# Moving the evacuation of the per-step segment sums from PSUM to SBUF out of `add_up` into a separate deferred call

A Trainium2 kernel in Tile, reviewed for correctness before it was run.

## The reference

~~~python
import numpy as np
import jax
import jax.numpy as jnp
def _softmax(x, axis=-1):
    return jax.nn.softmax(x, axis=axis)
def _gelu(x):
    return jax.nn.gelu(x, approximate=True)
def _silu(x):
    return jax.nn.silu(x)
def _sigmoid(x):
    return jax.nn.sigmoid(x)
def _layernorm(x, axis=-1, eps=1e-05):
    m = jnp.mean(x, axis=axis, keepdims=True)
    v = jnp.var(x, axis=axis, keepdims=True)
    return (x - m) / jnp.sqrt(v + eps)
def _scatter_add(tgt, idx, src, axis=0):
    return tgt.at[idx].add(src)
def _segment_sum(src, seg, n):
    return jax.ops.segment_sum(src, seg, n)
kernel_name = 'mk_gnn_resnorm_d1_gnn_r8_b42399'
def setup_inputs(seed: int=0):
    np.random.seed(seed)
    _w = jnp.asarray
    def _rec_inputs():
        import jax
        import jax.numpy as jnp
        _gk = jax.random.key(seed)
        x = -0.000202 + 1 * jax.random.normal(jax.random.fold_in(_gk, 1), (12500, 128), jnp.float32)
        _s = jax.random.randint(jax.random.fold_in(_gk, 2), (200000,), 0, 12500, jnp.int32)
        _d = jax.random.randint(jax.random.fold_in(_gk, 3), (200000,), 0, 12500, jnp.int32)
        _loop = jnp.arange(12500, dtype=jnp.int32)
        src = jnp.concatenate([_s, _d, _loop])
        dst = jnp.concatenate([_d, _s, _loop])
        _o = jnp.argsort(dst, stable=True)
        src = src[_o]
        dst = dst[_o]
        return (x, src, dst)
    x, src, dst = _rec_inputs()
    def _L0_gnn_setup():
        import jax, jax.numpy as jnp
        import numpy as np
        N_NODES = 6250
        N_EDGES = 100000
        IN_FEAT = 128
        OUT_FEAT = 128
        key = jax.random.key(seed)
        ks = jax.random.split(key, 9)
        s = 1.0 / np.sqrt(IN_FEAT)
        return {'x': jax.random.normal(ks[0], (N_NODES, IN_FEAT), dtype=jnp.float32), 'src': jax.random.randint(ks[1], (N_EDGES,), 0, N_NODES), 'dst': jax.random.randint(ks[2], (N_EDGES,), 0, N_NODES), 'W1': jax.random.uniform(ks[3], (IN_FEAT, OUT_FEAT), jnp.float32, -s, s), 'b1': jax.random.uniform(ks[4], (OUT_FEAT,), jnp.float32, -s, s), 'W2': jax.random.uniform(ks[5], (OUT_FEAT, 1), jnp.float32, -s, s), 'b2': jax.random.uniform(ks[6], (1,), jnp.float32, -s, s), 'W4': jax.random.uniform(ks[7], (IN_FEAT, OUT_FEAT), jnp.float32, -s, s), 'b4': jax.random.uniform(ks[8], (OUT_FEAT,), jnp.float32, -s, s)}
    _L0_gnn_all = _L0_gnn_setup()
    _L0_gnn_in = {k: v for k, v in _L0_gnn_all.items() if k in ('W1', 'b1', 'W2', 'b2', 'W4', 'b4')}
    del _L0_gnn_all
    return {'x': x, 'src': src, 'dst': dst, 'L0_gnn_W1': _L0_gnn_in['W1'], 'L0_gnn_b1': _L0_gnn_in['b1'], 'L0_gnn_W2': _L0_gnn_in['W2'], 'L0_gnn_b2': _L0_gnn_in['b2'], 'L0_gnn_W4': _L0_gnn_in['W4'], 'L0_gnn_b4': _L0_gnn_in['b4']}
def reference(x, src, dst, L0_gnn_W1, L0_gnn_b1, L0_gnn_W2, L0_gnn_b2, L0_gnn_W4, L0_gnn_b4):
    import jax
    import jax.numpy as jnp
    def _L0_gnn_ref(x, src, dst, W1, b1, W2, b2, W4, b4):
        import jax, jax.numpy as jnp
        import numpy as np
        N_NODES = 6250
        N_EDGES = 100000
        IN_FEAT = 128
        OUT_FEAT = 128
        n_nodes = x.shape[0]
        theta = x[dst] - x[src]
        w = jax.nn.sigmoid(jax.nn.relu(theta @ W1 + b1) @ W2 + b2)
        w_theta = w * theta
        agg = jax.ops.segment_sum(w_theta, dst, num_segments=n_nodes)
        indeg = jax.ops.segment_sum(jnp.ones((dst.shape[0], 1), x.dtype), dst, num_segments=n_nodes)
        return agg + indeg * (x @ W4 + b4)
    x = _layernorm(x + _L0_gnn_ref(x, src, dst, L0_gnn_W1, L0_gnn_b1, L0_gnn_W2, L0_gnn_b2, L0_gnn_W4, L0_gnn_b4), axis=-1)
    return x
_drawn_inputs = setup_inputs
def setup_inputs(seed=0):
    import zlib
    import numpy as np
    out = dict(_drawn_inputs(seed))
    spreads = {}
    factors = {'L0_gnn_b1': 26.638}
    for name, (base, spread) in spreads.items():
        noise = np.random.default_rng([zlib.crc32(name.encode()), seed]).standard_normal(out[name].shape)
        drawn = base * np.exp(spread * noise) if base else spread * noise
        out[name] = jnp.asarray(drawn.astype(out[name].dtype))
    for name, factor in factors.items():
        out[name] = (out[name] * factor).astype(out[name].dtype)
    return out
~~~

## The kernel before

This version passed the check below.

Parts that the change does not touch are left out, as marked.

~~~python
from contextlib import ExitStack, contextmanager
import concourse.bass as bass
import concourse.tile as tile
from concourse import mybir
from concourse.bass import IndirectOffsetOnAxis, ds
from concourse.masks import make_identity
from concourse._compat import with_exitstack
F32 = mybir.dt.float32
BF16 = mybir.dt.bfloat16
F16 = mybir.dt.float16
I32 = mybir.dt.int32
U16 = mybir.dt.uint16
AF = mybir.ActivationFunctionType
OP = mybir.AluOpType
AX = mybir.AxisListType
SP = mybir.EngineType.SP
IN_ORDER = {mybir.EngineType.PE, mybir.EngineType.DVE, mybir.EngineType.Activation}
P = 128
D = 128
K = 8
J = K // 2
KV = 4
BE = K * P
SUB = 2
SW = 56
HALF = 64
AW = 130
ZW = 2 * AW
G = 4
TC = 8
TG = 7
NZ = 6
NW = 4
AHEAD = 4
LEAD = 3
LB = 5
NH = 8
NX = NH // 2
FIRST = P // K
MORE = 10
PLAIN = FIRST + MORE
HS = 16
HR = 40
HT = 2
HB = 8
HX = HB + SUB
RG = 4
HK = HR * HS
HQ = HK // P
HOT = P * HT
LEADS = (0, 1, 2, 2, 3, 4, 5, 6, 6, 7)
NU = 4
BP = J * P
RW = BP + HK
NO = 3
NY = 3
W0 = 4
LISTS = 2
S2 = P // LISTS
CE = 1656
HL = CE // LISTS
WL = HL + 1
BL = BE // LISTS
BPL = BL // 2
HE = HS // LISTS
HKL = HR * HE
BIG = 1 << 14
AREA = 1 << 14
TOP = (1 << 23) + 63 * AREA
MOVES = 9
LOW = 9
UNIT = 2.0 ** -23
REL = HOT << LOW
NOT = P
EPS = 1e-5
# ... lines 76 to 89 left out
):
    nc = tc.nc
    N = x.shape[0]
    E = src.shape[0]
    E1 = PLAIN * BE
    NS = PLAIN - (E1 - E) // CE
    NF = PLAIN + (E - E1) // CE
    TAIL = E - E1 - (NF - PLAIN) * CE
    NK = NS // SUB
    JT = -(-TAIL // (2 * P))
# ... lines 100 to 104 left out
    n0 = len(chunks) * P * TC
    while n0 < N:
        t = max(1, (N - n0) // P)
        p_ = min(P, (N - n0) // t)
        chunks.append((n0, p_, t))
        n0 += p_ * t
    const = ctx.enter_context(tc.tile_pool(name="const", bufs=1))
    dram = ctx.enter_context(tc.tile_pool(name="dram", bufs=1, space=bass.MemoryType.DRAM))
    z = dram.tile([N, 2 * D], F32, name="z")
    u_d = dram.tile([N, D], F32, name="u_d")
    ep = ctx.enter_context(tc.tile_pool(name="edges", bufs=1))
    pp = ctx.enter_context(tc.tile_pool(name="placed", bufs=2))
    sets = [(s0, min(S2, NS - s0), min(S2, NF - s0)) for s0 in range(PLAIN, NS, S2)]
    placed = {0: (const.tile([P, K, PLAIN], I32, name="src0"),
                  const.tile([P, K, PLAIN], BF16, name="rel0"), None)}
# ... lines 120 to 127 left out
    def load(i):
        s0, n, full = sets[i]
        es = ep.tile([P, WL], I32, name="es")
        ed = ep.tile([P, WL], I32, name="ed")
        dp = ep.tile([P, 1], I32, name="dp")
# ... lines 133 to 150 left out
    of_buf = const.tile([P, HT * RG * HB * HS], F32, name="of")
    tabs = const.tile([P, HR, HT, D], F32, name="tabs")
# ... lines 153 to 171 left out
    wts = const.tile([P, 2, D], F32, name="wts")
# ... lines 173 to 177 left out
    wni = const.tile([P, 2, D], F32, name="wni")
# ... lines 179 to 182 left out
    for name, v in (("w2_r", W2), ("b4_r", b4)):
        rows[name] = const.tile([P, D], F32, name=name)
# ... lines 185 to 187 left out
    w2_c = const.tile([P, 1], F32, name="w2_c")
    nc.sync.dma_start(w2_c, W2)
    b2_c = const.tile([P, 1], F32, name="b2_c")
# ... lines 191 to 194 left out
    ident_b = const.tile([P, P], BF16, name="ident_b")
    iota_row = const.tile([P, P], F32, name="iota_row")
    nc.gpsimd.iota(iota_row, pattern=[[1, P]], base=0, channel_multiplier=0,
                   allow_small_or_imprecise_dtypes=True)
    iota_p = const.tile([P, 1], F32, name="iota_p")
    nc.gpsimd.iota(iota_p, pattern=[[0, 1]], base=0, channel_multiplier=1,
                   allow_small_or_imprecise_dtypes=True)
    lag = const.tile([P, HALF], F32, name="lag")
# ... lines 203 to 217 left out
    places = const.tile([P, 1 << LOW], I32, name="places")
    nc.gpsimd.iota(places, pattern=[[1, 1 << LOW]], base=0, channel_multiplier=0)
    nc.vector.tensor_scalar(places, places, 1 << 29, None, op0=OP.bitwise_or)
    eps_c = const.tile([P, 1], F32, name="eps_c")
    nc.vector.memset(eps_c, EPS)
    ones_r = const.tile([1, P], F32, name="ones_r")
    nc.vector.memset(ones_r, 1.0)
    cps = ctx.enter_context(tc.tile_pool(name="ps_c", bufs=1, space=bass.MemoryType.PSUM))
    fix = cps.tile([P, 512], F32, name="fix")
# ... lines 227 to 230 left out
    own_f = const.tile([P, D], F32, name="own_f")
    gate = fix[:, 2 * P - 2 * K:2 * P].rearrange("p (i k) -> p i k", k=K)
    w2_f = w2_r.rearrange("p (o m) -> p o m", o=1)
    oh_all = const.tile([P, NO * RW], F32, name="oh")
    assert NO * BE <= NO * RW
    at_first = const.tile([P, PLAIN // SUB], F32, name="at_first")
    y2_buf = [const.tile([P, D], F32, name=f"y2{i}") for i in range(2 * NY)]
# ... lines 238 to 241 left out
    away = const.tile([P, 1], F32, name="away")
    mine = const.tile([P, 1], F32, name="mine")
    def constants():
        nc.vector.tensor_copy(ident_b, ident)
        nc.vector.tensor_scalar_mul(wneg, wts[:, 0, :], -1.0)
        nc.scalar.activation(fix[:, :HALF], iota_row[:, :HALF], AF.Copy)
        nc.scalar.activation(w2_b, w2_r, AF.Copy)
        half = const.tile([P, 1], F32, name="half")
        nc.vector.tensor_scalar(half, iota_p, float(HALF), -float(HALF), op0=OP.is_ge, op1=OP.mult)
# ... lines 251 to 256 left out
        nodes = const.tile([P, HT], F32, name="nodes")
        node_c = const.tile([P, 1], F32, name="node_c")
        nc.vector.tensor_scalar(node_c, iota_p, float(HT), None, op0=OP.mult)
        nc.vector.tensor_scalar(nodes, iota_row[:, :HT], node_c, -1.0, op0=OP.add, op1=OP.mult)
        most = const.tile([P, 1], F32, name="most")
        nc.vector.memset(most, float(SW + HKL))
        return nodes, most
    xw_buf = [const.tile([P, D], F32, name=f"xw{i}") for i in range(5)]
    u_buf = [const.tile([P, D], F32, name=f"u{i}") for i in range(3)]
    for t in xw_buf + u_buf:
        nc.vector.memset(t, 0.0)
    wxh_buf = [const.tile([P, HQ, AW], F32, name=f"wxh{i}") for i in range(3)]
# ... lines 269 to 271 left out
    xT_all = const.tile([P, HX, HK], F32, name="xT")
# ... lines 273 to 279 left out
    hot_src = const.tile([P, NU, RG * HB * HS], F16, name="hot_src")
    hots = {}
    zbuf = [const.tile([P, K, ZW], F32, name=f"zbuf{i}") for i in range(NZ)]
# ... lines 283 to 297 left out
    stage = [t[:, :, :2 * D] for t in zbuf[NX:]]
    stage.append(xT_flat[:, HX * HK - 2 * BE:].rearrange("p (k d) -> p k d", k=K))
    assert late_at + NS <= HX * HK - 2 * BE
    for i in range(NX, NZ):
# ... lines 302 to 304 left out
    def gather(s, eighth=None, behind=None):
# ... lines 306 to 309 left out
        for k in ks:
            if gathers:
                rest = nc.gpsimd.engine_nop()
                tc.add_manual_dep(
                    rest.ins, gathers[-1].ins.name,
                    mybir.DependencyInfo(mybir.DependencyClass.NoSync, mybir.DependencyReason.DATA),
                    reason="between two gathers")
                gathers.append(rest)
            ins = nc.gpsimd.indirect_dma_start(
                out=rows_of(s)[:, k, :], out_offset=None, in_=z if s >= NH else x,
# ... lines 320 to 322 left out
            if s < NH and 0 <= at < len(table_steps):
                waits.append((table_steps[at], mybir.DependencyClass.Sync))
            if behind is not None:
                waits.append((behind, mybir.DependencyClass.Sync))
            for other, kind in waits:
                tc.add_manual_dep(
                    ins.ins, other.ins.name,
                    mybir.DependencyInfo(kind, mybir.DependencyReason.DATA), reason="gathers' pace")
            gathers.append(ins)
    base_f = early(NS)[0:1, :]
    first_c = xT_flat[:, late_at:late_at + NS]
    first_b = const.tile([1, NS], I32, name="first_b")
    step_c = const.tile([P, NK], F32, name="step_c")
    nc.vector.memset(step_c[:, 0:1], 0.0)
    NB = 12
    bad = const.tile([P, 8 + NB * len(sets)], F32, name="bad")
    nc.vector.memset(bad, 0.0)
    def bases(c0, c1, ps):
# ... lines 341 to 344 left out
        pb = ps.tile([P, P * G], F32, name="pxa")[:, :c1 - c0]
# ... lines 346 to 373 left out
    def first_turned(t, ps):
        n = t.shape[0]
        f = turn_f[:n]
        nc.scalar.activation(f, t, AF.Copy)
        pt = ps.tile([P, P * G], F32, name="pxa")[:, :n]
        nc.tensor.transpose(pt, f, ident[:n, :n])
        return pt.rearrange("p (s k) -> p k s", k=K)
    def place_first_src(s0, m, ps, t):
        return nc.scalar.activation(placed[0][0][:, :, s0:s0 + m], first_turned(t, ps), AF.Copy)
    def place_first_dst(s0, m, ps, t):
        pt = first_turned(t, ps)
# ... lines 385 to 388 left out
        nc.vector.tensor_tensor(o, pt, spread_k(first_c), op=OP.subtract)
        nc.scalar.activation(placed[0][1][:, :, s0:s0 + m], o, AF.Copy)
        check(o, SW)
    def place(i, scratch, es, ed, dp):
# ... lines 393 to 397 left out
        c = ep.tile([P, 24], F32, name="col")
# ... lines 399 to 408 left out
        t = ep.tile([P, WL], F32, name="et")
        nc.scalar.activation(t[:, :HL], ed[:, :HL], AF.Identity, scale=float(BIG), bias=c[:, 0:1])
        left = ep.tile([P, WL], F32, name="ew")
# ... lines 412 to 416 left out
        C = -(-HL // 2)
        for j in range(2):
            at = slice(j * C, min(j * C + C, HL))
            m = at.stop - at.start
            step = ep.tile([P, C], F32, name="st")[:, :m]
            v.tensor_sub(step, ed[:, at.start + 1:at.stop + 1], ed[:, at])
            q = ep.tile([P, P * G], F32, name="eq")[:, :m]
# ... lines 424 to 434 left out
        key = ep.tile([P, WL], F32, name="ed")
# ... lines 436 to 447 left out
        was = ep.tile([P, WL], F32, name="es")
        v.tensor_scalar(was.bitcast(I32), turn, (HR - 1) << 23, None, op0=OP.bitwise_xor)
        yield "k"
        tops = ep.tile([P, WL], F32, name="ed")[:, :HKL].rearrange("p (r e) -> p r e", e=HE)
# ... lines 452 to 462 left out
        free = ep.tile([P, WL], F32, name="ew")
# ... lines 464 to 467 left out
        hd = ep.tile([P, P * G], F32, name="eq").bitcast(BF16)
# ... lines 469 to 480 left out
        hrel = pp.tile([P, S2, HQ], BF16, name="hrel")
        for q0 in range(0, HQ, G):
# ... lines 483 to 488 left out
            for at in (slice(h * S2, (h + 1) * S2) for h in range(LISTS)):
                nc.scalar.activation(hrel[at, :, q0:q0 + n_q].rearrange("p j q -> p q j"), pt[at, :, at],
                                     AF.Copy)
        hot_s = dram.tile([HR // RG, S2, LISTS, RG * HE], F16, name=f"hot_s{i}")
        rows_d = dram.tile([S2, RW], BF16, name=f"off_d{i}")
# ... lines 494 to 501 left out
        w = ep.tile([P, WL], I32, name="ed")
        NC = 4
        C = -(-WL // NC)
        assert 3 * C <= WL - HKL // 2 and 2 * HKL <= WL - HKL // 2
        for j in range(NC):
            at = slice(j * C, min(j * C + C, WL))
            m = at.stop - at.start
            pw = ep.tile([P, 2 * C + 1], F32, name="sc")
# ... lines 510 to 544 left out
        for r in range(MOVES):
            m = 1 << r
            u = ep.tile([P, WL], I32, name="ew" if r % 2 else "et")
            bit = ep.tile([P, WL], I32, name="ed" if r else "ew")
# ... lines 549 to 553 left out
        to = ep.tile([P, WL], I32, name="ed")[:, :BL]
# ... lines 555 to 557 left out
        off = ep.tile([P, P * G], F32, name="eq").bitcast(BF16)[:, :BPL]
# ... lines 559 to 562 left out
        t = ep.tile([P, WL], F32, name="ew")
        nc.scalar.activation(t[:, :BPL], to[:, :, 0], AF.Identity, bias=c[:, 1:2])
        v.tensor_scalar(t[:, BPL:BL], to[:, :, 1], float(NOT), None, op0=OP.is_ge)
        src_i = pp.tile([P, K, S2], I32, name="src_i")
        rel = pp.tile([P, K, S2], BF16, name="rel")
        low = ep.tile([P, WL], I32, name="es")[:, :BL]
        v.tensor_scalar(low, w[:, :BL], BIG - 1, None, op0=OP.bitwise_and)
        f = low.bitcast(F32)
        nc.scalar.activation(f, low, AF.Copy)
        ends = f.rearrange("p (e h) -> p h e", h=2)
        for e, to in ((ends, src_i), (t[:, :BL].rearrange("p (h e) -> p h e", h=2), rel)):
# ... lines 574 to 579 left out
            for h in range(2):
                nc.scalar.activation(
                    to[:, h], pt[:, h].rearrange("p k (l s) -> p l k s", l=LISTS), AF.Copy)
        placed[s0] = src_i, rel, rows_d
    with tc.manual_schedule(engines={SP}), tc.tile_pool(name="work", bufs=2) as wp, tc.tile_pool(
        name="ps_y", bufs=2, space=bass.MemoryType.PSUM
    ) as ps_y, tc.tile_pool(
        name="ps_l", bufs=1, space=bass.MemoryType.PSUM
    ) as ps_l:
        parts, blocks = {}, {}
        batch = []
        ready = []
        xTs = []
        def next_xT():
            xTs.append(xT_buf[len(xTs) % len(xT_buf)])
            return xTs[-1]
        turn_y = [0]
        def y_tile():
# ... lines 598 to 600 left out
            return ps_y.tile([P, G, D], F32, name="y")
        def bank(name="pxa"):
            return ps_l.tile([P, P * G], F32, name=name)
# ... lines 604 to 609 left out
        def table_chunk(c, xt):
# ... lines 611 to 613 left out
            for g0 in range(0, m, G):
# ... lines 615 to 617 left out
                for j in range(g):
                    pe = nc.tensor.transpose(px[:, j, :np_], xt[:np_, g0 + j, :], ident[:np_, :np_])
                table_steps.append(pe)
                xT = next_xT()
                nc.scalar.activation(xT[:, :g, :np_], px[:, :g, :np_], AF.Copy)
                py = y_tile()[:np_, :g]
                pu = ps_l.tile([P, G, D], F32, name="pd")[:np_, :g]
# ... lines 625 to 631 left out
                for j in range(g):
                    pe = nc.tensor.matmul(pu[:, j, :], xT[:, j, :np_], wts[:, 1, :],
                                          start=False, stop=j == g - 1)
                table_steps.append(pe)
                nc.scalar.activation(zt[:np_, at, :D], py, AF.Copy)
                nc.scalar.activation(us[:np_, at, :], pu, AF.Copy)
            act = nc.scalar.activation(zt[:np_, :m, D:], xt[:np_, :m, :], AF.Copy)
            for to, t in ((z, zt), (u_d, us)):
                nc.sync.dma_start(
# ... lines 641 to 648 left out
        def load_block(b):
            xw = xw_buf[b % len(xw_buf)]
            blocks[b] = {"first": [], "xw": xw}
            y2 = blocks[b]["y2"] = y2_buf[b % NY]
            y2b = blocks[b]["y2b"] = y2_buf[NY + b % NY] if b * SUB >= PLAIN else y2
            x2 = blocks[b]["x2"] = y2 if b >= W0 else x2_buf[b]
            for h in range(SUB):
                first = nc.values_load(
                    first_b[0:1, b * SUB + h:b * SUB + h + 1], engines=[SP], min_val=0, max_val=N - SW,
                    skip_runtime_bounds_check_because="first_b is at most N - SW")
                blocks[b]["first"].append(first)
                nc.sync.dma_start(xw[h * HALF:h * HALF + SW, :], x[ds(first, SW), :])
                rows = z[ds(first, SW), :D] if b >= W0 else x[ds(first, SW), :]
                to = y2b if h and b * SUB >= PLAIN else x2
                nc.sync.dma_start(to[h * HALF:h * HALF + SW, :], rows)
            if b * SUB >= PLAIN:
                (_, _, rows_d), i = set_of(b * SUB)
                to_all = wp.tile([P, RW], BF16, name="to_all")
                for h in range(SUB):
                    nc.sync.dma_start(
                        to_all[h * HALF:(h + 1) * HALF, :],
                        rows_d[i + h:i + h + 1, :].to_broadcast([HALF, RW]))
                blocks[b]["to_all"] = to_all
        def load_u(b):
            u = blocks[b]["u"] = u_buf[b % len(u_buf)]
            for h, first in enumerate(blocks[b]["first"]):
                nc.sync.dma_start(u[h * HALF:h * HALF + SW, :], u_d[ds(first, SW), :])
        xwT = early(P)
        def window(b):
            d = blocks[b]
            pw = bank()
            nc.tensor.transpose(pw[:, :P], d["x2"], ident)
            nc.scalar.activation(xwT, pw[:, :P], AF.Copy)
            pw = bank()
            nc.tensor.matmul(pw[:, :D], xwT, wts[:, 0, :], start=True, stop=True)
            for h in range(SUB):
                at = slice(h * HALF, h * HALF + SW)
                nc.scalar.activation(d["y2"][at], pw[at, :D], AF.Copy)
        def plain_oh(b):
            return oh_all[:, b % NO * BE:(b % NO + 1) * BE]
# ... lines 689 to 695 left out
        def place_one_hots():
            turned = const.tile([P, 1], F32, name="turned")
# ... lines 698 to 702 left out
        def one_hot(s, halves=(0, 1)):
# ... lines 704 to 716 left out
            if 0 in halves:
                newest_act[0] = nc.scalar.activation(
                    oh, blocks[b]["to_all"], AF.Abs, scale=mine, bias=away)
            if 1 in halves:
                newest_act[0] = nc.scalar.activation(oh, oh, AF.Relu, scale=-1.0, bias=1.0)
                for i in range(SUB):
                    parts[s + i] = {"oh": oh[i * HALF:(i + 1) * HALF]}
        def y_of(s):
            b, h = divmod(s, SUB)
            return blocks[b]["y2b" if h else "y2"][h * HALF:(h + 1) * HALF, :]
        def spread_y(s):
            d = parts[s]
            d["y"] = []
            for k0 in range(0, K, J):
                y = y_tile() if s < PLAIN - 1 else ps_y.tile([P, G, D], F32, name="y")
                d["y"].append(y)
                if s < NH:
                    px = bank().rearrange("p (k e) -> p k e", e=P)
                    for j in range(J):
                        nc.tensor.transpose(px[:, j, :], rows_of(s)[:, k0 + j, :], ident)
                    xT = next_xT()
                    nc.scalar.activation(xT, px[:, :J, :], AF.Copy)
                    for j in range(J):
                        nc.tensor.matmul(y[:, j, :], xT[:, j, :], wneg, start=j == 0, stop=False,
# ... lines 741 to 745 left out
        def one_hot_w(s):
            (_, rel, _), i = set_of(s)
            parts[s]["ow"] = []
            for k0 in range(0, K if s < PLAIN else J, J):
                ow = wp.tile([P, J, HALF], F32, name="ow", bufs=6)
                nc.vector.tensor_tensor(
                    ow, iota_f.to_broadcast([P, J, HALF]),
                    rel[:, k0:k0 + J, i:i + 1].to_broadcast([P, J, HALF]), op=OP.is_equal)
                parts[s]["ow"].append(ow)
        asks = [0]
        def ask(s, behind):
# ... lines 757 to 760 left out
        def logits(s):
            zs = rows_of(s)
            lg = parts[s]["lg"] = wp.tile([P, K, 1], F32, name="lg")
# ... lines 764 to 786 left out
        def gate_sums(s):
# ... lines 788 to 791 left out
            if s >= PLAIN:
                (_, rel, _), i = set_of(s)
                nc.scalar.activation(wx[:, :J, D + 1:], rel[:, J:, i:i + 1], AF.Copy, bias=1.0)
        def scale_rows(s, tiles):
            wx = own_of(s)
            for i, k in enumerate(tiles):
                last = nc.scalar.activation(wx[:, k, :D], wx[:, k, :D], AF.Copy, scale=wx[:, k, D:D + 1])
                if i % 2:
                    ask(s, last)
# ... lines 801 to 817 left out
        for g, lead in enumerate(LEADS):
            for at in range(PLAIN - lead, NS, HB):
                fetches.append((max(at, PLAIN), g, min(at + HB, NS)))
        fetches.sort()
        fetches = [(*f, i) for i, f in enumerate(fetches)]
        EP = RG * HS
        def hot_load(f):
            i0, g, i1, i = f
            a = i0
            while a < i1:
                (hot_s, _, n), j = hot_set(a)
                m = min(i1 - a, n - j)
# ... lines 830 to 841 left out
        def hot_products(f):
# ... lines 843 to 846 left out
            pd = ps_l.tile([P, G, P], F32, name="pd").rearrange("p g e -> p (g e)")[:, :w]
# ... lines 848 to 853 left out
        def hot_out(f, pd):
# ... lines 855 to 858 left out
            a = i0
            while a < i1:
                j = (a - PLAIN) % HX
                m = min(i1 - a, HX - j)
                nc.scalar.activation(to[:, j:j + m, q, :, x:x + RG * HE], pd[:, a - i0:a - i0 + m], AF.Copy)
                a += m
        def tables():
# ... lines 866 to 874 left out
        def products_ahead(s, t):
            if t < NS:
                y = ps_y.tile([P, G, D], F32, name="y")
# ... lines 878 to 921 left out
        def hot_weights(s):
            wx = parts[s]["wxh"]
            for q in range(HQ):
                last = nc.scalar.activation(wx[:, q, :D], hot_x(s, q), AF.Copy, scale=wx[:, q, D:D + 1])
            ask(s, last)
            (_, hrel, _), j = hot_set(s)
            owh = parts[s]["owh"] = wp.tile([P, HQ, HALF], F32, name="owh", bufs=3)
# ... lines 929 to 931 left out
        def shift(b):
            sh = blocks[b]["sh"] = wp.tile([P, HALF], F32, name="sh")
# ... lines 934 to 938 left out
        bank_a = ps_l.tile([P, P * G], F32, name="pa")
        def sums_of(s):
            b, h = divmod(s, SUB)
            return bank_a[h * HALF:(h + 1) * HALF, b % 2 * AW:b % 2 * AW + AW]
        def rows_in(s):
            h = s % SUB
            return slice(h * HALF, (h + 1) * HALF)
# ... lines 946 to 950 left out
        def last_terms_of(s):
            d = parts.pop(s)
            terms = []
            if s < PLAIN:
                terms += [(d["ow"][1][:, k, :], own_of(s)[:, J + k, :]) for k in range(J)]
            else:
                terms += [(d["owh"][:, q, :], d["wxh"][:, q, :]) for q in range(HQ)]
            if s:
                at = rows_in(s - 1)
                terms.append((blocks[s // SUB]["sh"][at], blocks[(s - 1) // SUB]["a"][at]))
            return terms
        def add_up(s, t):
            both = []
            if s is not None:
                terms = terms_of(s)
                both.append([(sums_of(s), *x, i == 0, False) for i, x in enumerate(terms)])
            if t is not None:
                terms = last_terms_of(t)
                both.append([(sums_of(t), *x, False, i == len(terms) - 1) for i, x in enumerate(terms)])
            for i in range(max(len(x) for x in both)):
                for x in both:
                    if i < len(x):
                        to, one, w, first, last = x[i]
                        newest[0] = nc.tensor.matmul(to, one, w, start=first, stop=last)
            if t is not None:
                b, h = divmod(t, SUB)
                if h == 0:
                    blocks[b]["a"] = wp.tile([P, AW], F32, name="a", bufs=3)
                nc.scalar.activation(blocks[b]["a"][rows_in(t)], sums_of(t), AF.Copy)
        def own(b):
            d = blocks[b]
            a = d["a"]
            plain = b * SUB < PLAIN
            sw = wp.tile([P, 2], F32, name="sw")
            nc.scalar.activation(sw, a[:, D:], AF.Copy, bias=1.0)
            newest_act[0] = nc.scalar.activation(own_f, d["xw"], AF.Copy, scale=sw[:, 0:1])
            d["deg"] = a[:, D + 1:] if plain else sw[:, 1:]
        rooted = []
        minus = const.tile([P, LB], F32, name="minus")
        nc.vector.memset(minus, -0.5)
        def root():
            for sd, mv, of in rooted:
                m = len(of)
                ready.extend((first, vb, mv[:, j, 0:1], sd[:, j:j + 1])
                             for j, (first, vb) in enumerate(of))
            rooted.clear()
        def normalize(b):
            root()
            d = blocks[b]
            mine = own_f
            nc.vector.tensor_sub(mine, mine, d["a"][:, :D])
            if not batch:
                batch.append((wp.tile([P, LB, 2], F32, name="mv"), []))
            mv, of = batch[0]
            i = len(of)
            v = wp.tile([P, D], F32, name="v", bufs=LB + 1)
            nc.vector.scalar_tensor_tensor(
                v, d["u"], d["deg"], mine, op0=OP.mult, op1=OP.add)
            st = wp.tile([P, nc.vector.BN_STATS_DIM], F32, name="st")
            nc.vector.bn_stats(st, v)
            nc.vector.bn_aggr(mv[:, i, :], st)
            of.append((d["first"], v))
            left = NK - 1 - b
            if len(of) == LB or left < 3:
                m = len(of)
                sd = wp.tile([P, LB], F32, name="sd")
                for p in (
# ... lines 1018 to 1020 left out
                    tc.add_manual_dep(
                        p.ins, gathers[-1].ins.name,
                        mybir.DependencyInfo(mybir.DependencyClass.NoSync, mybir.DependencyReason.DATA),
                        reason="between two gathers")
                    gathers.append(p)
                rooted.append((sd, mv, of))
                batch.clear()
            if left < 3:
                root()
            for _ in range(min(1 if left >= 12 else 3, len(ready))):
                first, vb, mean, rstd = ready.pop(0)
                o = wp.tile([P, D], F32, name="o", bufs=2)
                nc.vector.tensor_scalar(o, vb, mean, rstd, op0=OP.subtract, op1=OP.mult)
# ... lines 1034 to 1040 left out
        def chunk():
            c = len(done)
            xts.extend(table_load(i) for i in range(len(xts), min(c + 3, len(chunks))))
            done.append(table_chunk(c, xts[c]))
        first = place_first_src(0, FIRST, ps_l, src_f)
        gathered = [0]
        def gather_first():
            while gathered[0] < AHEAD and (gathered[0] + 1) * len(chunks) <= (len(done) + 1) * NH:
                gather(gathered[0])
                gathered[0] += 1
# ... lines 1051 to 1065 left out
        def advance(kinds, n=1):
            for _ in range(n):
# ... lines 1068 to 1070 left out
                if steps[1] is None:
                    steps[0] = None
        while len(done) < len(chunks):
            chunk()
            gather_first()
# ... lines 1076 to 1096 left out
        def spend(kinds, most=NS):
            while most and credit[0] > 0 and steps[0] is not None and steps[1] in kinds:
                credit[0] -= cost[steps[1]]
                advance(kinds)
                most -= 1
        def early_part(s):
            b, h = divmod(s, SUB)
            if s == NH:
                tables()
            credit[0] = min(credit[0] + 8.0, 8.0) if s < PLAIN - 5 else 400.0
            spend("kc" if s < NH else "kcbsnmp")
            if s == PLAIN - 4:
                credit[0] = 400.0
                spend("kcbsnmzp")
                assert steps[0] is None
                credit[0] = 0.0
            now = 2 * (s - (PLAIN - 9))
            due = fetches[now:now + 2] if 0 <= now < len(LEADS) else []
            for f in due + [f for f in rest_of if max(f[0] - 5, PLAIN - 3) == s]:
                hot_load(f)
            if h == 0:
                fetch(b + 2)
                if b + 1 < W0:
                    window(b + 1)
                if b:
                    load_u(b - 1)
            if h == 1:
                load_dst((s + 3) // SUB)
            asks[0] = 0
            if s + AHEAD < NH:
                gather(s + AHEAD)
            if s:
                add_up(s - 1, s - 2 if s > 1 else None)
            one_hot_w(s)
            logits(s)
            if s + 1 < PLAIN:
                spread_y(s + 1)
            else:
                products_ahead(NS, PLAIN)
                products_ahead(PLAIN, PLAIN + 1)
            gate_sums(s)
            weigh(s)
            if s + 2 < PLAIN and h == 0:
                one_hot(s + 2)
            if h == 0:
                shift(b)
            if h and b:
                own(b - 1)
            if h == 0 and b > 1:
                normalize(b - 2)
            for f in due:
                hot_tiles(f)
                hot_out(f, hot_products(f))
            if tiled:
                f = tiled.pop()
                opened.append((f, hot_products(f)))
            if opened:
                hot_out(*opened.pop())
            now = due_at(s, 3)
            for f in now[:-1]:
                hot_tiles(f)
                hot_out(f, hot_products(f))
            for f in now[-1:]:
                hot_tiles(f)
                if s == PLAIN - 1:
                    opened.append((f, hot_products(f)))
                else:
                    tiled.append(f)
            if s + 2 >= PLAIN:
                one_hot(PLAIN + 2 * h)
        for s in range(PLAIN):
            early_part(s)
        load_u(PLAIN // SUB - 1)
        normalize(PLAIN // SUB - 2)
        add_up(PLAIN - 1, PLAIN - 2)
        add_up(None, PLAIN - 1)
        own(PLAIN // SUB - 1)
        normalize(PLAIN // SUB - 1)
        def part(s):
            b, h = divmod(s, SUB)
            asks[0] = 0
            credit[0] = min(credit[0] + (3.3 if s < PLAIN + S2 else 2.85), 6.0)
            if s in turns:
                edges[s + 3] = turns[s], load(turns[s])
            if s in edges:
                i, loaded = edges.pop(s)
                assert steps[0] is None
                steps[:] = place(i, lambda: bank("last"), *loaded), "k"
            for f in rest_of:
                if f[0] - 5 == s:
                    hot_load(f)
            if h == 0:
                fetch(b + 2)
                if b - 1 in blocks and "u" not in blocks[b - 1]:
                    load_u(b - 1)
            ended = h == 1 and PLAIN // SUB <= b - 1 < NK
            closed = h == 0 and PLAIN // SUB <= b - 2 < NK
            if opened:
                hot_out(*opened.pop())
            now = due_at(s, 3)
            if now:
                hot_tiles(now[0])
            if s < NS:
                logits(s)
            if PLAIN <= s - 1 < NS:
                add_up(s - 1, s - 2 if s - 2 >= PLAIN else None)
            if s == NS:
                add_up(None, NS - 1)
            if s < NS:
                hot_logits(s)
            if now:
                opened.append((now[0], hot_products(now[0])))
            if s < NS:
                open_gate(s)
                gate_sums(s)
            if s < NS:
                weigh_rest(s, 0)
                weigh_rest(s, 1)
                hot_gate(s)
                hot_weights(s)
                one_hot_w(s)
                weigh(s)
                if now[1:]:
                    hot_out(*opened.pop())
                    hot_tiles(now[1])
                advance("p")
                products_ahead(s + 1, s + 2)
                if now[1:]:
                    opened.append((now[1], hot_products(now[1])))
            if ended and s < NS:
                own(b - 1)
            if h == 0 and s + 4 < NS:
                one_hot(s + 4, (0,))
            if h == 0 and s < NS:
                shift(b)
            if h == 1 and s + 3 < NS:
                one_hot(s + 3, (1,))
            if closed:
                normalize(b - 2)
            if s == NS:
                own(NK - 1)
                normalize(NK - 1)
            ask(s, newest_act[0])
            spend("kcbsnmz")
        with tc.manual_schedule(engines=IN_ORDER):
            for s in range(PLAIN, NS + 1):
                part(s)
    bad_i = const.tile([P, 1], I32, name="bad_i")
    with tc.tile_pool(name="post_ps", bufs=1, space=bass.MemoryType.PSUM) as pps:
        one = const.tile([P, 1], F32, name="one")
        nc.vector.tensor_reduce(one, bad, AX.X, OP.max)
        pb = pps.tile([P, P], F32, name="pb2")
        nc.tensor.transpose(pb, one.to_broadcast([P, P]), ident)
        nc.vector.tensor_reduce(one, pb, AX.X, OP.max)
        nc.vector.tensor_scalar(bad_i, one, 0.0, None, op0=OP.is_gt)
# ... lines 1252 to 1254 left out
def any_dst(tc, x, out, src, dst, wneg, wts, b1, W2, b2_c, b4, b4_r, ident, iota_row, iota_p, eps_c):
    nc = tc.nc
    N = x.shape[0]
    E = src.shape[0]
    NT = -(-N // P)
    NF = N // P
    NR = (NT + 1) * P
    groups = [(t, min(TG, NF - t), P) for t in range(0, NF, TG)]
    if N % P:
        groups.append((NF, 1, N % P))
    with tc.tile_pool(name="g_dram", bufs=1, space=bass.MemoryType.DRAM) as dram:
        z = dram.tile([NR, 2 * D], F32, name="z")
        acc = dram.tile([NR, AW], F32, name="acc")
        with tc.tile_pool(name="g_pre", bufs=1) as ep:
            ZW = 3 * AW
            zero = ep.tile([P, ZW], F32, name="zero")
# ... lines 1271 to 1278 left out
        with tc.tile_pool(name="g_tab", bufs=2) as tp, tc.tile_pool(
            name="g_tab_ps", bufs=2, space=bass.MemoryType.PSUM
        ) as tps:
            for t0, nt, n in groups:
                xs = tp.tile([P, TG, D], F32, name="gx")
# ... lines 1284 to 1288 left out
                ny = tp.tile([P, TG, D], F32, name="gny")
                for j in range(nt):
                    px = tps.tile([P, P], F32, name="gpx")
                    nc.tensor.transpose(px[:, :n], xs[:n, j, :], ident[:n, :n])
                    xT = tp.tile([P, P], F32, name="gxT")
                    nc.scalar.activation(xT[:, :n], px[:, :n], AF.Copy)
                    py = tps.tile([P, D], F32, name="gpy")
                    nc.tensor.matmul(py[:n], xT[:, :n], wneg, start=True, stop=True)
                    nc.scalar.activation(ny[:n, j, :], py[:n], AF.Copy)
                nc.sync.dma_start(rows[:, :, :D], ny[:n, :nt, :])
        with tc.tile_pool(name="gen1", bufs=1) as g1, tc.tile_pool(
            name="gen", bufs=2
        ) as gp, tc.tile_pool(name="gen_ps", bufs=2, space=bass.MemoryType.PSUM) as gps:
            lower = g1.tile([P, P], F32, name="lower")
            nc.vector.tensor_scalar(lower, iota_row, iota_p, None, op0=OP.is_lt)
            spare = g1.tile([P, 1], F32, name="spare")
            nc.vector.tensor_scalar(spare, iota_p, float(N), None, op0=OP.add)
            b1_r = g1.tile([P, D], F32, name="b1_r")
            w2_r = g1.tile([P, D], F32, name="w2_r")
# ... lines 1308 to 1310 left out
            def block(e0, n_k, n_p):
                n_e = n_k * n_p
                si = gp.tile([P, K], I32, name="gsi")
                di = gp.tile([P, K], I32, name="gdi")
# ... lines 1315 to 1318 left out
                df = gp.tile([P, K], F32, name="gdf")
                nc.vector.tensor_copy(df[:n_p, :n_k], di[:n_p, :n_k])
                for k, n in enumerate([n_p] * n_k):
                    zs = gp.tile([P, 2 * D], F32, name="gzs")
                    zd = gp.tile([P, 2 * D], F32, name="gzd")
# ... lines 1324 to 1327 left out
                    h = gp.tile([P, D], F32, name="gh")
                    nc.vector.tensor_sub(h[:n], zs[:n, :D], zd[:n, :D])
                    nc.vector.tensor_add(h[:n], h[:n], b1_r[:n])
                    hs = gp.tile([P, D], F32, name="ghs")
                    lg = gp.tile([P, 1], F32, name="glg")
                    nc.vector.scalar_tensor_tensor(
                        hs[:n], h[:n], 0.0, w2_r[:n], op0=OP.max, op1=OP.mult, accum_out=lg[:n])
                    m = gp.tile([P, AW], F32, name="gm")
# ... lines 1336 to 1339 left out
                    pd = gps.tile([P, P], F32, name="gpd")
                    nc.tensor.transpose(pd[:, :n], df[:n, k:k + 1].to_broadcast([n, P]),
                                        ident[:n, :n])
                    same = gp.tile([P, P], F32, name="gsame")
                    nc.vector.tensor_scalar(same[:n, :n], pd[:n, :n], df[:n, k:k + 1], None,
                                            op0=OP.is_equal)
                    pm = gps.tile([P, AW], F32, name="gpm")
                    nc.tensor.matmul(pm[:n], same[:n, :n], m[:n], start=True, stop=True)
                    a = gp.tile([P, AW], F32, name="ga")
                    nc.scalar.activation(a[:n], pm[:n], AF.Copy)
                    e = gp.tile([P, P], F32, name="ge")
                    c = gp.tile([P, 4], F32, name="gc")
# ... lines 1352 to 1357 left out
                    to = gp.tile([P, 1], I32, name="gto")
# ... lines 1359 to 1369 left out
        with tc.tile_pool(name="g_fin", bufs=2) as fp, tc.tile_pool(
            name="g_fin_ps", bufs=2, space=bass.MemoryType.PSUM
        ) as fps:
            for t0, nt, n in groups:
                for j in range(nt):
                    r0 = (t0 + j) * P
                    a = fp.tile([P, AW], F32, name="fa")
                    nc.sync.dma_start(a[:n], acc[r0:r0 + n, :])
                    xs = fp.tile([P, D], F32, name="fx")
                    nc.sync.dma_start(xs[:n], x[r0:r0 + n, :])
                    px = fps.tile([P, P], F32, name="fpx")
                    nc.tensor.transpose(px[:, :n], xs[:n], ident[:n, :n])
                    xT = fp.tile([P, P], F32, name="fxT")
                    nc.scalar.activation(xT[:, :n], px[:, :n], AF.Copy)
                    py = fps.tile([P, D], F32, name="fpy")
                    nc.tensor.matmul(py[:n], xT[:, :n], wts[:, 1, :], start=True, stop=True)
                    u = fp.tile([P, D], F32, name="fu")
                    nc.vector.tensor_add(u[:n], py[:n], b4_r[:n])
                    sw = fp.tile([P, 1], F32, name="fsw")
                    nc.vector.tensor_scalar(sw[:n], a[:n, D:D + 1], 1.0, None, op0=OP.add)
                    v = fp.tile([P, D], F32, name="fv")
# ... lines 1391 to 1394 left out
                    st = fp.tile([P, nc.vector.BN_STATS_DIM], F32, name="fst")
                    nc.vector.bn_stats(st[:n], v[:n])
                    mv = fp.tile([P, 2], F32, name="fmv")
                    nc.vector.bn_aggr(mv[:n], st[:n])
                    sd = fp.tile([P, 1], F32, name="fsd")
                    nc.scalar.activation(sd[:n], mv[:n, 1:2], AF.Sqrt, bias=eps_c[:n])
                    nc.vector.reciprocal(sd[:n], sd[:n])
                    o = fp.tile([P, D], F32, name="fo")
# ... lines 1403 to 1405 left out
_INS = ['x', 'src', 'dst', 'L0_gnn_W1', 'L0_gnn_b1', 'L0_gnn_W2', 'L0_gnn_b2', 'L0_gnn_W4', 'L0_gnn_b4']
def kernel(**inputs):
# ... lines 1408 to 1412 left out
    for name in _INS:
        a = _np.ascontiguousarray(inputs[name])
        arrays[f"in_{name}_dram"] = a
        args.append(nc.dram_tensor(f"in_{name}_dram", a.shape, mybir.dt.from_np(a.dtype), kind="ExternalInput").ap())
    shape = tuple(inputs['x'].shape)
    args.append(nc.dram_tensor("out_0_dram", shape, F32, kind="ExternalOutput").ap())
# ... lines 1419 to 1423 left out
~~~

## The change

Each step's segment sums accumulate in `bank_a` and are then copied by ScalarE into the block's `a` tile, which supplies the carry matmul of the next step and later `own` and `normalize`. The copy was issued directly behind the matmuls, so on the in-order ScalarE queue it held back the gate work until TensorE had finished. `add_up` now records the step in `summed`, and `copy_sums()` issues the copies at a chosen place. In the early phase that is right after `add_up`; in the main loop it is after the gate and scaling work of the step.

~~~diff
--- before.py
+++ after.py
@@ -975,9 +975,14 @@
             if t is not None:
                 b, h = divmod(t, SUB)
                 if h == 0:
                     blocks[b]["a"] = wp.tile([P, AW], F32, name="a", bufs=3)
-                nc.scalar.activation(blocks[b]["a"][rows_in(t)], sums_of(t), AF.Copy)
+                summed.append(t)
+        summed = []
+        def copy_sums():
+            while summed:
+                t = summed.pop(0)
+                nc.scalar.activation(blocks[t // SUB]["a"][rows_in(t)], sums_of(t), AF.Copy)
         def own(b):
             d = blocks[b]
             a = d["a"]
             plain = b * SUB < PLAIN
@@ -1126,8 +1131,9 @@
             if s + AHEAD < NH:
                 gather(s + AHEAD)
             if s:
                 add_up(s - 1, s - 2 if s > 1 else None)
+                copy_sums()
             one_hot_w(s)
             logits(s)
             if s + 1 < PLAIN:
                 spread_y(s + 1)
@@ -1168,9 +1174,11 @@
             early_part(s)
         load_u(PLAIN // SUB - 1)
         normalize(PLAIN // SUB - 2)
         add_up(PLAIN - 1, PLAIN - 2)
+        copy_sums()
         add_up(None, PLAIN - 1)
+        copy_sums()
         own(PLAIN // SUB - 1)
         normalize(PLAIN // SUB - 1)
         def part(s):
             b, h = divmod(s, SUB)
@@ -1218,12 +1226,14 @@
                 weigh(s)
                 if now[1:]:
                     hot_out(*opened.pop())
                     hot_tiles(now[1])
+                copy_sums()
                 advance("p")
                 products_ahead(s + 1, s + 2)
                 if now[1:]:
                     opened.append((now[1], hot_products(now[1])))
+            copy_sums()
             if ended and s < NS:
                 own(b - 1)
             if h == 0 and s + 4 < NS:
                 one_hot(s + 4, (0,))
~~~

## The check

The check is the build for the chip, then a run in the instruction-level simulator with its race detector on. The run must end, and the outputs must be finite and agree with the reference within bounds. The ways it can end:

A. it passes
B. a data race: two accesses to the same memory (SBUF, PSUM or DRAM) that nothing orders, a PSUM bank conflict among them
C. a semaphore race: a wait that different increments can meet, or an increment or clear that is not ordered with a wait and can change what the wait sees
D. deadlock or hang: instructions wait on each other for ever, whether the build finds the cycle, the simulator stops, or the run times out
E. NaN or inf turns up in an output or on the way
F. wrong values: finite, but they differ from the reference by more than the check allows
G. a read of memory that was never written or still holds another tile's data, or an access out of bounds
H. the build refuses the kernel: no space, an operand or instruction that the hardware rules do not allow, or a check of the builder such as low-precision accumulation
I. the chip stops the program with an error

## The review, before the run

**Real sizes.** E = 412500, PLAIN = 26, E1 = 26624 and CE = 1656. So NS = 26 + 234 = 260 and NK = 130. The main loop runs `part(26)` to `part(260)`.

**Who needs the copy.** `blocks[b]["a"]` has three kinds of reader:
- `own(b)`;
- `normalize(b)`;
- the carry matmul of the following step, in `last_terms_of`: `terms.append((blocks[s // SUB]["sh"][at], blocks[(s - 1) // SUB]["a"][at]))`.

The carry is the tight one. Finishing step t needs the copy of t-1 to be issued already.

**Early phase.** `copy_sums()` follows `add_up(s - 1, s - 2 ...)` at once, so the order is unchanged. After the loop, `add_up(PLAIN - 1, PLAIN - 2)`, `copy_sums()`, `add_up(None, PLAIN - 1)`, `copy_sums()` keeps the carry ahead of its reader. Safe.

**Main loop, ordinary trips.** `part(s)` finishes s-2 and copies it later in the same trip. `part(s+1)` finishes s-1 and reads the copy of s-2. Safe. The first case, `part(28)`, finishes step 26 and reads the copy of 25 made in the early phase. Safe.

**`own` and `normalize`.** With h = 1, `own(b-1)` needs step 2b-1 = s-2. The second `copy_sums()` stands before it. `normalize(b-2)` comes later still. Safe.

**PSUM.** `sums_of` uses partition half h and columns `b % 2 * AW`. Steps s and s-2 share a half but not columns, and s-4 is the previous user of the same columns. By the Trainium skill's PSUM page, a start clears written-bits over the bank in the written quadrants and leaves the data. Starting s therefore leaves the sums of s-2 intact, and their copy is issued one trip earlier anyway. Tile orders same-bank accesses. Safe.

**Slots of `a`.** With three buffers, block b is first written in part 2b+2. The last reader of block b-3 is `normalize(b-3)` in part 2b-2. No cycle appears on the in-order queues.

**Last trip, `part(260)`.** This trip calls `add_up` twice:

- `if PLAIN <= s - 1 < NS: add_up(s - 1, ...)` runs `add_up(259, 258)`. Step 258 is h = 0 of block 129, so a new tile is made by `blocks[b]["a"] = wp.tile([P, AW], F32, name="a", bufs=3)`. Then `summed.append(258)` runs, and nothing has written the tile.
- `if s == NS: add_up(None, NS - 1)` follows with no `copy_sums()` between. `last_terms_of(259)` gives the term `blocks[129]["sh"][0:64]` with `blocks[129]["a"][0:64]`. The matmul reading that tile is issued now.

The first `copy_sums()` in this trip is the one before `if ended`. The one inside `if s < NS` is skipped because s = NS. It copies 258 and 259 after both sets of matmuls.

Before the change, the activation inside the first `add_up` wrote `a[0:64]` before the second call. Now the read precedes the tile's first write in program order. Tile records a write-after-read edge, which fixes the wrong order in place.

The tile has no slot at the read, because the slot comes with the first write. If an address is given anyway, the three-deep ring puts it over the `a` of block 126. The simulator refuses bytes that belong to an earlier tile. Without that refusal, steps 258 and 259 would lose their carry and the last window would hold wrong sums.

**Least trust.** The two adjacent `add_up` calls in `part(NS)`. The same pair after the early loop received a `copy_sums()` between them, and this one did not.

**Other points.** Shapes, dtypes and the copied values are unchanged. `summed` is bound before any call of `add_up`. No semaphores are written by hand in the changed code.

Chances: A 4, B 2, C 1, D 4, E 3, F 5, G 74, H 6, I 1.

Forecast: G.

## The result

The version read memory that it had not written, or went out of bounds.

~~~text
RuntimeError: Attempt to read data for sbuf tensor a_35320 (id: 1963) accessed memory that's potentially conflicting with
  - a_34797 (line 978, id: 1921)
~~~

## The repair

A later version passed the same check. Against the failing version:

~~~diff
--- before.py
+++ after.py
@@ -1203,18 +1203,19 @@
                 hot_out(*opened.pop())
             now = due_at(s, 3)
             if now:
                 hot_tiles(now[0])
             if s < NS:
                 logits(s)
             if PLAIN <= s - 1 < NS:
                 add_up(s - 1, s - 2 if s - 2 >= PLAIN else None)
             if s == NS:
+                copy_sums()
                 add_up(None, NS - 1)
             if s < NS:
                 hot_logits(s)
             if now:
                 opened.append((now[0], hot_products(now[0])))
             if s < NS:
                 open_gate(s)
                 gate_sums(s)
             if s < NS:
~~~

## Why

**The fault.** Before the change, `add_up` itself wrote the sums of the step it had just finished into `blocks[b]["a"]`. The change replaces that write by `summed.append(t)` and leaves the write to `copy_sums()`. A call that finishes the next step reads the tile through `blocks[(s - 1) // SUB]["a"][at]` in `last_terms_of`. A copy must therefore stand between any two calls that finish neighbouring steps.

Ordinary trips of `part` finish one step each and copy it later in the same trip. The last trip finishes two. NS works out at 260, so in `part(260)`:

1. `add_up(s - 1, s - 2 ...)` is `add_up(259, 258)`. Step 258 is the first half of block 129, so `blocks[b]["a"] = wp.tile([P, AW], F32, name="a", bufs=3)` makes a new tile. Step 258 is put on `summed`, and nothing is written.
2. `add_up(None, NS - 1)` finishes 259. Its carry term pairs `sh` of block 129 with rows 0 to 63 of the new tile, and the matmul that reads them is issued here.
3. The `copy_sums()` inside `if s < NS` is skipped. The one before `if ended and s < NS` then copies 258 and 259, after the read.

TensorE and ScalarE each keep code order here under `tc.manual_schedule(engines=IN_ORDER)`, and Tile tracks a write that follows a read of the same tile, so the copy is not moved ahead of the matmul. The read meets bytes of the slot's earlier tile. The tool says so: the read of `a_35320` conflicts with `a_34797 (line 978, id: 1921)`. Counting from the diff's hunk header, line 978 of the failing version is the `wp.tile` line for `a`.

**The repair.** Its single added line is the `copy_sums()` before `add_up(None, NS - 1)`, under `if s == NS`. It writes rows 0 to 63 of block 129's `a` from `sums_of(258)` before the carry reads them, which restores the old order. This cures the fault, because the right data now precedes the read. The later `copy_sums()` still copies 259 ahead of `own(NK - 1)`.

The line acts in one trip only, and the version with it passes. That run shows that the deferred copies in the early phase and in trips 26 to 259 pass the check as they stand. The printed repair touches nothing else.

**Not settled.** The message does not tie either tile number to a block. That `a_35320` belongs to block 129 follows from where the repair acts. That `a_34797` belongs to block 126 is only inferred from `bufs=3`. Why the build gave the tile an address although its first write came after a read is not shown either.

## On a chip

By the code, yes, though no chip run is shown. The carry matmul of step 259 would take whatever the slot still held, probably an older block's sums, in place of step 258's sums, and could leave finite but wrong sums in the last window. How many output rows would differ depends on `sh`, whose filling is left out above.

## The review in hindsight

The review named the fault and chose the right letter. The deciding step was to follow the last trip separately: "`if s == NS: add_up(None, NS - 1)` follows with no `copy_sums()` between". It then compared this pair with the pair after the early loop, which had received a copy between its calls. The tool's message, with an earlier `a` tile from line 978, fits its prediction that the simulator would refuse bytes of an earlier tile.

One consequence was stated wrongly: "steps 258 and 259 would lose their carry". Step 258 takes its carry from rows 64 to 127 of block 128's `a`. Those rows hold step 257, which `part(259)` finishes and copies in the same trip. Only the carry from 258 into 259 is bad, as applying `rows_in(s - 1)` and `(s - 1) // SUB` to both steps would have shown.

## What to carry to other kernels

When a write is moved out of a helper into a deferred call, list every reader of the written tile, including the helper's own next call, and check that the deferred call stands before each one. Walk the last trip of the loop separately: a drain step may call the helper twice in a row, and guards such as `if s < NS` may skip the new call. A tile that is read before its first write may still pass the build and fail only in the simulator, as bytes of an earlier tile in the same slot.
